# AdaLN block: convolutional token mixer, then routed mixture of experts

A Trainium2 kernel in Tile, and a series of changes to it. Each change is traced through the code, then its result is given.

Four sequences of 512 tokens pass through a generator, `sequence(b)`, in four segments that the driver interleaves: modulation and norms, convolution and projections, routing with scatter into DRAM tables, then weights and the shared expert. `experts(s)` runs own and overflow blocks over each table, `combine(b)` gathers and sums eight rows per token, and `dense(b)` is a fallback under `tc.If` when overflow blocks run out. Most `work` tiles come from `own`, which gives one slot per tag and parity of `b`. PSUM is split into `ps_m[0]`, `ps_m[1]`, `ps_x` and `ps_y` with two banks each. Data dependencies and slot releases are tracked automatically, and `behind` adds order-only edges on one engine.

## The inputs

The reference program's inputs, by name, type and shape:

~~~text
L0_attn_x: float32 [4, 512, 128]
L0_attn_norm_w: float32 [128]
L0_attn_in_w: float32 [512, 128]
L0_attn_in_b: float32 [512]
L0_attn_dwa_k: float32 [256, 1, 4]
L0_attn_dwa_b: float32 [256]
L0_attn_A: float32 [256, 16]
L0_attn_Bm: float32 [16, 256]
L0_attn_sym_k: float32 [256, 1, 9]
L0_attn_sym_b: float32 [256]
L0_attn_pw_w: float32 [256, 256]
L0_attn_pw_b: float32 [256]
L0_attn_ha_w: float32 [128, 256]
L0_attn_ha_b: float32 [128]
L0_attn_hb_w: float32 [128, 256]
L0_attn_hb_b: float32 [128]
L0_attn_fuse_w: float32 [256, 256]
L0_attn_fuse_b: float32 [256]
L0_attn_out_w: float32 [128, 256]
L0_attn_out_b: float32 [128]
L0_ffn_router_w: float32 [160, 128]
L0_ffn_expert_bias: float32 [160]
L0_ffn_w_gate: float32 [160, 64, 128]
L0_ffn_w_down: float32 [160, 128, 64]
L0_ffn_w_gate_shared: float32 [64, 128]
L0_ffn_w_down_shared: float32 [128, 64]
L0_c: float32 [4, 128]
L0_wmod: float32 [128, 768]
~~~

## The kernel

This version passes the check below.

~~~python
from contextlib import ExitStack, nullcontext
import concourse.bass as bass
import concourse.tile as tile
from concourse import mybir
from concourse._compat import with_exitstack
from concourse.bass import ds, ts
from concourse.masks import make_identity
F32 = mybir.dt.float32
BF16 = mybir.dt.bfloat16
I32 = mybir.dt.int32
U32 = mybir.dt.uint32
AF = mybir.ActivationFunctionType
ALU = mybir.AluOpType
AX = mybir.AxisListType
PSUM = bass.MemoryType.PSUM
P = 128
B, L, D = 4, 512, 128
DI, DS, DC = 256, 16, 4
KS = 2 * DC + 1
PAD = KS // 2
E, INTER, TOPK = 160, 64, 8
ROUTED_SCALE = 2.5
BLK = 64
NPAIR = E // 2
NOV = 56
GP = 8
OWN = E * BLK
ROWS = OWN + NOV * P
NGO = NPAIR // GP
NCH, ECH = 4, E // 4
JCH = ECH // 2
NT = L // P
MARK = 2.0**23
VECS = {}
MATS = {}
def _columns(table, widths):
    at = 0
    for name, n in widths:
        table[name] = slice(at, at + n)
        at += n
    return at
NVEC = _columns(
    VECS,
    [
        ("cT", B), ("norm_w", 1), ("in_b", 4), ("dwa_k", 2 * DC), ("dwa_b", 2), ("sym_k", 2 * KS),
        ("sym_b", 2), ("pw_b", 2), ("ha_b", 1), ("hb_b", 1), ("fuse_b", 2),
    ],
)
NMAT = _columns(
    MATS,
    [
        ("out_wT", 2 * D), ("router_wT", E), ("w_gsT", INTER), ("A", 2 * DS), ("BmT", 2 * DS),
        ("in_wT", 2 * DI), ("pw_w", 2 * DI), ("ha_wT", DI), ("hb_wT", DI),
        ("fuse_wT", 2 * DI),
    ],
)
NKEEP = MATS["BmT"].stop
@with_exitstack
def adaln_block(
    ctx: ExitStack, tc: tile.TileContext, x_rows, vecs, wmod, mats, lines, w_gd, w_dsT, w_ov, out_rows
):
    nc = tc.nc
    const = ctx.enter_context(tc.tile_pool(name="const", bufs=1))
    work = ctx.enter_context(tc.tile_pool(name="work", bufs=2))
    moe = ctx.enter_context(tc.tile_pool(name="moe", bufs=2))
    ps_m = [ctx.enter_context(tc.tile_pool(name=f"ps_m{i}", bufs=2, space=PSUM)) for i in range(2)]
    ps_x = ctx.enter_context(tc.tile_pool(name="ps_x", bufs=2, space=PSUM))
    ps_y = ctx.enter_context(tc.tile_pool(name="ps_y", bufs=2, space=PSUM))
    dram = ctx.enter_context(tc.tile_pool(name="dram", bufs=1, space=bass.MemoryType.DRAM))
    def rows_of(t, b):
        return t[ds(b * L, L), :].rearrange("(t p) f -> p t f", t=NT)
    def bank(i, name):
        return ps_m[i % 2].tile([P, 512], F32, tag="a", name=name)
    def tiles(ap):
        return ap.rearrange("p (t f) -> p t f", t=NT)
    def own(b, shape, dtype, tag, name):
        return work.tile(shape, dtype, tag=f"{tag}{b % 2}", name=f"{name}_{b}", bufs=1)
    def resident(g, shape, name):
        return const.tile(shape, F32, tag=f"w{g}", name=name)
    x_sb = [work.tile([P, NT, D], F32, tag="base", name=f"x{b}", bufs=B) for b in range(B)]
    vec = const.tile([P, NVEC], F32, name="vec")
    nc.sync.dma_start(vec, vecs)
    nc.sync.dma_start(x_sb[0], rows_of(x_rows, 0))
    early = resident(NGO - 2, [P, 2 * GP * P], "early")
    zero, silu_t, wmod_sb = early[:, 0 : 4 * D], early[:, ds(4 * D, 4 * D)], early[:, ds(8 * D, 6 * D)]
    nc.scalar.dma_start(wmod_sb, wmod)
    mat0 = resident(NGO - 1, [P, NMAT - NKEEP], "mat0")
    nc.sync.dma_start(mat0, mats[:, ds(NKEEP, NMAT - NKEEP)])
    mat = const.tile([P, NKEEP], F32, name="mat")
    nc.sync.dma_start(mat, mats[:, 0:NKEEP])
    line = own(1, [1, E + D], F32, "low", "line")
    nc.scalar.dma_start(line, lines)
    wds = const.tile([INTER, D], F32, name="wds")
    nc.scalar.dma_start(wds, w_dsT)
    nc.sync.dma_start(x_sb[1], rows_of(x_rows, 1))
    nc.vector.memset(zero, 0.0)
    tables, results = [], []
    for i in range(2):
        t = dram.tile([ROWS, D], F32, tag=f"table{i}", name=f"table{i}")
        tables.append(t)
        t = dram.tile([ROWS, D], F32, tag=f"result{i}", name=f"result{i}")
        results.append(t)
    def clear(i):
        nc.sync.dma_start(
            tables[i].rearrange("(p i r) f -> p i (r f)", p=P, r=4),
            zero.unsqueeze(1).to_broadcast([P, ROWS // P // 4, 4 * D]),
        )
    clear(0)
    for b in range(2, B):
        nc.sync.dma_start(x_sb[b], rows_of(x_rows, b))
    clear(1)
    def v(name, i=0):
        at = VECS[name].start + i
        return vec[:, at : at + 1]
    def m(name):
        at = MATS[name]
        if at.start < NKEEP:
            return mat[:, at]
        return mat0[:, at.start - NKEEP : at.stop - NKEEP]
    ident = const.tile([P, P], F32, name="ident")
    make_identity(nc, ident)
    ones_e = const.tile([P, E], F32, name="ones_e")
    nc.vector.memset(ones_e, 1.0)
    ones = ones_e[0:1, 0:P]
    minus_half = const.tile([P, NT], F32, name="minus_half")
    nc.vector.memset(minus_half, -0.5)
    epsilon = {}
    for eps in (1e-5, 1e-6):
        epsilon[eps] = const.tile([P, 1], F32, tag=f"eps{eps}", name=f"eps{len(epsilon)}")
        nc.vector.memset(epsilon[eps], eps)
    ones16 = const.tile([P, P], BF16, name="ones16")
    nc.vector.memset(ones16, 1.0)
    tri = const.tile([P, P], BF16, name="tri")
    nc.gpsimd.affine_select(
        out=tri, in_=ones16, compare_op=ALU.is_gt, fill=0.0, base=0, pattern=[[1, P]], channel_multiplier=-1
    )
    mark = const.tile([P, P], BF16, name="mark")
    nc.vector.tensor_scalar_mul(mark, ident, MARK)
    i_e = own(1, [P, E], I32, "s", "i_e")
    nc.gpsimd.iota(i_e, pattern=[[1, E]], base=0, channel_multiplier=0)
    i_q = const.tile([P, 1], I32, name="i_q")
    nc.gpsimd.iota(i_q, pattern=[[0, 1]], base=0, channel_multiplier=1)
    key_own = const.tile([P, E], F32, name="key_own")
    nc.vector.tensor_copy(key_own, i_e)
    far = const.tile([P, E], F32, name="far")
    nc.vector.tensor_scalar(far, key_own, -float(BLK), float(OWN - BLK), ALU.mult, ALU.add)
    nc.vector.tensor_scalar_mul(key_own, key_own, 2.0**15 + BLK)
    iota_q = const.tile([P, 1], F32, name="iota_q")
    nc.vector.tensor_copy(iota_q, i_q)
    short = const.tile([1, 2], I32, name="short")
    silu_c = const.tile([P, B], F32, name="silu_c")
    nc.scalar.activation(silu_c, vec[:, VECS["cT"]], AF.Silu)
    silu_t = silu_t.rearrange("p (b c) -> p b c", b=B)
    nc.vector.tensor_copy(silu_t, silu_c.unsqueeze(2).to_broadcast([P, B, P]))
    gb_tok = const.tile([P, B, D], F32, name="gb_tok")
    def away_from_zero(b, g):
        sign = own(b, [P, D], F32, "fm", "sign")
        nc.vector.tensor_scalar(sign, g, 0.0, 2.0, ALU.is_ge, ALU.mult)
        size = own(b, [P, D], F32, "s", "size")
        nc.vector.scalar_tensor_tensor(size, g, -1.0, g, ALU.mult, ALU.max)
        nc.vector.tensor_scalar_max(size, size, 0.25)
        nc.vector.scalar_tensor_tensor(g, sign, -1.0, size, ALU.add, ALU.mult)
    def modulation(b):
        mod = own(b, [P, 5, D], F32, "mod", "mod")
        for i in range(2):
            pm = bank(b, f"pm{b}_{i}")
            nc.tensor.matmul(pm[:, 0 : 3 * D], silu_t[:, b, :], wmod_sb[:, ds(i * 3 * D, 3 * D)], start=True, stop=True)
            n = (3 - i) * D
            nc.scalar.copy(mod[:, ds(3 * i, 3 - i), :].rearrange("p k f -> p (k f)"), pm[:, 0:n])
            if i:
                nc.scalar.copy(gb_tok[:, b, :], pm[:, ds(2 * D, D)])
            nc.vector.tensor_scalar_add(mod[:, 3 * i + 1, :], mod[:, 3 * i + 1, :], 1.0)
            away_from_zero(b, gb_tok[:, b, :] if i else mod[:, 2, :])
        return mod
    def wide(ap):
        return ap.unsqueeze(1).to_broadcast([P, NT, D])
    def inverse_root(early_norm, out, x, scale, eps):
        if early_norm:
            nc.vector.tensor_scalar(out, x, scale, eps, ALU.mult, ALU.add)
            nc.gpsimd.tensor_tensor(out, out, minus_half, ALU.pow)
        else:
            nc.scalar.activation(out, x, AF.Sqrt, bias=epsilon[eps], scale=scale)
            nc.vector.reciprocal(out, out)
    def normed(b, x, name):
        st = own(b, [P, NT, 6], F32, "st", f"st_{name}")
        mv = own(b, [P, NT, 2], F32, "mv", f"mv_{name}")
        with behind(b - 1, "conv") if name == "a" else nullcontext():
            for t in range(NT):
                nc.vector.bn_stats(st[:, t, :], x[:, t, :])
                nc.vector.bn_aggr(mv[:, t, :], st[:, t, :])
        rs = own(b, [P, NT], F32, "rs", f"rs_{name}")
        inverse_root(b == 0 or (b == 1 and name == "a"), rs, mv[:, :, 1], 1.0, 1e-5)
        off = own(b, [P, NT], F32, "off", f"off_{name}")
        nc.vector.scalar_tensor_tensor(off, mv[:, :, 0], -1.0, rs, ALU.mult, ALU.mult)
        u = own(b, [P, NT, D], F32, "u", f"u_{name}")
        for t in range(NT):
            if b == 0 and t % 2 == 0:
                nc.vector.tensor_scalar(
                    u[:, t, :], x[:, t, :], rs[:, t : t + 1], off[:, t : t + 1], ALU.mult, ALU.add
                )
            else:
                nc.scalar.activation(
                    u[:, t, :], x[:, t, :], AF.Identity, bias=off[:, t : t + 1], scale=rs[:, t : t + 1]
                )
        return u
    def keep_warm(n, t):
        pw = ps_x.tile([P, 512], F32, tag="x", name=f"pw_{t.name}")
        for _ in range(n):
            nc.tensor.matmul(pw[:, 0:256], ident, t.rearrange("p t f -> p (t f)")[:, 0:256], start=True, stop=True)
    ready, halves, keep, last = {}, {}, {}, {}
    def behind(b, what):
        return tc.issue_after(last[what, b].ins) if (what, b) in last else nullcontext()
    def behind_first(b, what):
        return behind(0, what) if b == 1 else nullcontext()
    def sequence(b):
        x = x_sb[b]
        with behind(b - 1, "conv"):
            mod = modulation(b)
        u = normed(b, x, "a")
        h = own(b, [P, NT, D], F32, "h", "h")
        nc.vector.tensor_mul(u, u, wide(mod[:, 1, :]))
        last["h", b] = nc.vector.tensor_add(h, u, wide(mod[:, 0, :]))
        if b == 0:
            keep_warm(6, h)
        ssq = own(b, [P, NT], F32, "ssq", "ssq")
        hn = own(b, [P, NT, D], F32, "u", "hn")
        for t in range(NT):
            nc.scalar.activation(hn[:, t, :], h[:, t, :], AF.Square, accum_out=ssq[:, t : t + 1])
        rr = own(b, [P, NT], F32, "rs", "rr")
        inverse_root(b < 2, rr, ssq, 1.0 / D, 1e-6)
        px = bank(b, f"px_h{b}")
        for t in range(NT):
            nc.scalar.activation(hn[:, t, :], h[:, t, :], AF.Copy, scale=rr[:, t : t + 1])
            nc.tensor.transpose(px[:, ts(t, P)], hn[:, t, :], ident)
        hf = own(b, [P, L], F32, "fm", "hf")
        nc.scalar.copy(hf, px)
        yield
        val = own(b, [P, 2, L + 2 * PAD], F32, "val", "val")
        nc.vector.memset(val[:, :, 0:PAD], 0.0)
        nc.vector.memset(val[:, :, PAD + L :], 0.0)
        low = own(b, [P, L], F32, "low", "low")
        nc.vector.memset(low[:, 0:2], 0.0)
        nc.vector.memset(low[:, L - 2 : L], 0.0)
        def spare(pool, tag, name):
            return pool.tile([P, 512], F32, tag=tag, name=name) if b < 2 else bank(b, name)
        def project(ph, o):
            nc.tensor.matmul(ph, in_wn[:, ts(o, P)], hf, start=True, stop=True)
            return ph
        gate = own(b, [P, 2, L], F32, "gate", "gate")
        with behind(b - 1, "out"):
            for c in (1, 0):
                ph = project(bank(b, f"ph{b}_{2 + c}"), 2 + c)
                nc.scalar.activation(val[:, c, PAD : PAD + L], ph, AF.Identity, bias=v("in_b", 2 + c))
        with behind_first(b, "rank"):
            for o in range(2):
                ph = project(spare(ps_x, "x", f"ph{b}_{o}"), o)
                nc.scalar.activation(gate[:, o, :], ph, AF.Sigmoid, bias=v("in_b", o))
        out_bg = own(b, [P, D], F32, "out_bg", "out_bg")
        nc.vector.tensor_mul(out_bg, out_bt, mod[:, 2, :])
        nc.vector.tensor_mul(h, h, wide(mod[:, 2, :]))
        out_wg = own(b, [P, 2, D], F32, "out_wg", "out_wg")
        nc.vector.tensor_mul(out_wg, out_wT, mod[:, 2, :].unsqueeze(1).to_broadcast([P, 2, D]))
        s = own(b, [P, 2, L], F32, "s", "s")
        pu = bank(b, f"pu{b}")
        with behind_first(b, "turned"):
            for c in range(2):
                nc.tensor.matmul(pu, taps[:, c, :], val[:, c, PAD : PAD + L], start=(c == 0), stop=(c == 1))
        for k in range(DC):
            at, to, n = ds(32 * k, 32), max(0, 1 - k), L - abs(k - 1)
            with behind_first(b, "prob"):
                nc.scalar.copy(low[at, to : to + n], pu[at, to + k - 1 : to + k - 1 + n])
        pc = spare(ps_y, "y", f"pc{b}")
        for k in range(KS):
            with behind_first(b, "turned" if k < 3 else "logits0" if k < 5 else "logits1"):
                nc.tensor.matmul(pc, dia[:, k, :], val[:, 0, k : k + L], start=(k == 0), stop=(k == KS - 1))
        with behind(b - 1, "h2"):
            nc.vector.tensor_scalar(s[:, 1, :], val[:, 1, 0:L], v("sym_k", KS), v("sym_b", 1), ALU.mult, ALU.add)
        for k in range(1, KS):
            with behind(b - 1, "h2" if k < 3 else "slots"):
                last["conv", b] = nc.vector.scalar_tensor_tensor(
                    s[:, 1, :], val[:, 1, k : k + L], v("sym_k", KS + k), s[:, 1, :], ALU.mult, ALU.add
                )
        nc.scalar.activation(s[:, 1, :], s[:, 1, :], AF.Silu)
        last["silu", b] = nc.scalar.activation(s[:, 0, :], pc, AF.Silu, bias=v("sym_b", 0))
        nc.vector.tensor_add(h, h, x)
        nc.vector.tensor_add(h, h, wide(out_bg))
        for o in range(2):
            py = bank(b, f"py{b}_{o}")
            with behind_first(b, "rank"):
                nc.tensor.matmul(py, w_low[:, ts(o, P)], low, start=True, stop=False)
            for c in (1, 0):
                nc.tensor.matmul(py, w_sym[:, c, ts(o, P)], s[:, c, :], start=False, stop=(c == 0))
            nc.vector.scalar_tensor_tensor(
                gate[:, o, :], py, bias_y[:, o : o + 1], gate[:, o, :], ALU.add, ALU.mult
            )
        po = tiles(bank(b, f"po{b}"))
        for t in range(NT):
            for c in range(2):
                last["out", b] = nc.tensor.matmul(
                    po[:, t, :], gate[:, c, ts(t, P)], out_wg[:, c, :], start=(c == 0), stop=(c == 1)
                )
        yield
        x1 = x
        nc.vector.tensor_add(x1, po, h)
        if b == 0:
            keep_warm(6, x1)
        u = normed(b, x1, "f")
        px = bank(b, f"px_g{b}")
        for t in range(NT):
            last["turned", b] = nc.tensor.transpose(px[:, ts(t, P)], u[:, t, :], ident)
        h2f = own(b, [P, L], F32, "fm", "h2f")
        shift, scale = mod_f[:, b : b + 1], mod_f[:, B + b : B + b + 1]
        if b == 0:
            nc.vector.tensor_scalar(h2f[:, 0 : L // 2], px[:, 0 : L // 2], scale, shift, ALU.mult, ALU.add)
            nc.scalar.activation(h2f[:, L // 2 :], px[:, L // 2 :], AF.Identity, bias=shift, scale=scale)
        else:
            nc.scalar.activation(h2f, px, AF.Identity, bias=shift, scale=scale)
        prob = own(b, [P, NT, E], F32, "s", "prob")
        for half in range(2):
            pl = bank(b, f"pl{b}_{half}")
            for i in range(2):
                t = 2 * half + i
                for part in range(3):
                    nc.tensor.matmul(
                        pl[:, ts(i, E)], ones16[0:1, :], bias_r[:, part, :], start=(part == 0), stop=False
                    )
                last[f"logits{half}", b] = nc.tensor.matmul(
                    pl[:, ts(i, E)], h2f[:, ts(t, P)], m("router_wT"), start=False, stop=True
                )
            last["prob", b] = nc.scalar.activation(
                prob[:, ds(2 * half, 2), :], pl[:, 0 : 2 * E].rearrange("p (i e) -> p i e", i=2), AF.Sigmoid
            )
        top = own(b, [P, NT, TOPK], F32, "top", "top")
        repl = own(b, [P, NT, E], F32, "gate", "repl")
        chosen = own(b, [P, NT, E], BF16, "out_wg", "chosen")
        for half in range(2):
            for t in (2 * half, 2 * half + 1):
                nc.vector.max(out=top[:, t, :], in_=prob[:, t, :])
                nc.vector.match_replace(
                    out=repl[:, t, :], in_to_replace=top[:, t, :], in_values=prob[:, t, :], imm_value=-1.0
                )
            at = ds(2 * half, 2)
            nc.vector.tensor_scalar(chosen[:, at, :], repl[:, at, :], 0.0, None, ALU.is_lt)
        h2 = own(b, [P, NT, D], F32, "h2", "h2")
        nc.vector.tensor_mul(u, u, wide(mod[:, 4, :]))
        last["h2", b] = nc.vector.tensor_add(h2, u, wide(mod[:, 3, :]))
        pn = bank(b, f"pn{b}")
        for t in range(NT):
            nc.tensor.matmul(pn[:, 0:E], ones16, chosen[:, t, :], start=(t == 0), stop=(t == NT - 1))
        n = pn[:, 0:E]
        ranks = own(b, [P, 6, E], F32, "val", "ranks")
        new, away = ranks[:, 4, :].bitcast(I32), ranks[:, 5 - b % 2, :]
        cum = ranks[:, 5, :] if b % 2 else own(b, [P, E], F32, "cum", "cum")
        if b % 2 == 0:
            nc.vector.tensor_single_scalar(new, n, P - 1.0 - BLK, ALU.add)
        else:
            was = halves[b // 2]
            nc.vector.scalar_tensor_tensor(new, n, P - 1.0 - BLK, was["cap"], ALU.add, ALU.subtract)
        nc.vector.tensor_single_scalar(new, new, 7, ALU.logical_shift_right)
        nc.vector.tensor_tensor_scan(
            cum, ones_e, new, 0.0 if b % 2 == 0 else was["cum"][:, E - 1 : E], ALU.mult, ALU.add
        )
        nc.vector.tensor_sub(away, cum, new)
        if b % 2:
            nc.vector.tensor_sub(away, away, was["new"])
        nc.vector.scalar_tensor_tensor(away, away, float(P), far, ALU.mult, ALU.add)
        if b % 2:
            nc.vector.tensor_sub(away, away, was["moved"])
        key_at = key_own if b % 2 == 0 else was["key"]
        keys = own(b, [P, NT, TOPK], F32, "keys", "keys")
        k2 = ranks[:, 0:4, :].rearrange("p (h i) e -> p h i e", h=2)
        for half in range(2):
            pr = spare(ps_y, "y", f"pr{b}_{half}")
            for i in range(2):
                t = 2 * half + i
                for q in range(t + 1):
                    nc.tensor.matmul(
                        pr[:, ts(i, E)], tri if q == t else ones16, chosen[:, q, :],
                        start=(q == 0), stop=False,
                    )
                last["rank", b] = nc.tensor.matmul(pr[:, ts(i, E)], mark, chosen[:, t, :], start=False, stop=True)
            rank = pr[:, 0 : 2 * E].rearrange("p (i e) -> p i e", i=2)
            k1 = k2[:, half, :, :]
            def both(ap):
                return ap.unsqueeze(1).to_broadcast([P, 2, E])
            if b % 2 == 0:
                nc.vector.scalar_tensor_tensor(k1, rank, MARK + BLK, both(away), ALU.is_ge, ALU.mult)
            else:
                nc.vector.scalar_tensor_tensor(k1, rank, -MARK - BLK, both(was["cap"]), ALU.add, ALU.is_ge)
                nc.vector.tensor_mul(k1, k1, both(away))
            nc.vector.tensor_add(k1, k1, rank)
            nc.vector.tensor_add(k1, k1, both(key_at))
            for i in range(2):
                nc.vector.max(out=keys[:, 2 * half + i, :], in_=k1[:, i, :])
        ikey = own(b, [P, NT, TOPK], I32, "ikey", "ikey")
        nc.vector.tensor_copy(ikey, keys)
        slot_in = own(b, [P, NT, TOPK], U32, "slot_in", "slot_in")
        last["slots", b] = nc.vector.tensor_single_scalar(slot_in, ikey.bitcast(U32), 0x7FFF, ALU.bitwise_and)
        pick = own(b, [P, NT, TOPK], U32, "keys", "pick")
        for t in range(NT):
            for k in range(TOPK):
                at = pick[:, t, k : k + 1]
                with behind(b, "scatter"):
                    last["pick", b] = nc.gpsimd.tensor_copy(at, slot_in[:, t, k : k + 1])
                last["scatter", b] = nc.gpsimd.indirect_dma_start(
                    out=tables[b // 2], out_offset=bass.IndirectOffsetOnAxis(ap=at, axis=0),
                    in_=h2[:, t, :], in_offset=None, bounds_check=ROWS - 1, oob_is_err=False,
                )
                ins = last["scatter", b].ins
                tc.declare_no_dep(ins, group=f"dispatch{b // 2}", reason="different rows")
                tc.add_to_no_dep_group(f"dispatch{b // 2}", ins)
        with behind(b, "slots"):
            if b % 2 == 0:
                newf = own(b, [P, E], F32, "newf", "newf")
                nc.vector.tensor_copy(newf, new)
                moved = own(b, [P, E], F32, "moved", "moved")
                nc.vector.scalar_tensor_tensor(moved, newf, 1.0, away, ALU.is_ge, ALU.mult)
                cap = own(b, [P, E], F32, "cap", "cap")
                nc.vector.scalar_tensor_tensor(cap, newf, float(P), n, ALU.mult, ALU.subtract)
                key1 = own(b, [P, E], F32, "key1", "key1")
                nc.vector.tensor_add(key1, key_own, moved)
                nc.vector.tensor_add(key1, key1, n)
                halves[b // 2] = {"cap": cap, "cum": cum, "new": newf, "moved": moved, "key": key1}
            else:
                junk = ranks[0:NOV, 0, :]
                eo = own(b, [NOV, 2], F32, "eo", "eo")
                for i, c in enumerate((was["cum"], cum)):
                    nc.vector.scalar_tensor_tensor(
                        junk, c[0:NOV, :], iota_q[0:NOV], ones_e[0:NOV, :], ALU.is_le, ALU.mult,
                        accum_out=eo[:, i : i + 1],
                    )
                nc.vector.scalar_tensor_tensor(eo[:, 0:1], eo[:, 0:1], float(E), eo[:, 0:1], ALU.is_lt, ALU.mult)
                nc.vector.tensor_add(eo[:, 0:1], eo[:, 0:1], eo[:, 1:2])
                peo = bank(b, f"peo{b}")
                nc.tensor.matmul(peo[0:1, 0:NOV], eo[:, 0:1], ident[0:NOV, 0:NOV], start=True, stop=True)
                eo_row = work.tile([1, NOV], I32, tag="eo_row", name=f"eo_row{b}", bufs=2)
                nc.vector.tensor_scalar_min(eo_row, peo[0:1, 0:NOV], float(E - 1))
                nc.vector.tensor_single_scalar(
                    short[:, b // 2 : b // 2 + 1], cum[0:1, E - 1 : E], float(NOV), ALU.is_gt
                )
                halves[b // 2]["eo_row"] = eo_row
        yield
        with behind(b + 1, "conv"):
            row = work.tile([P, NT, TOPK], U32, tag="row", name=f"row{b}", bufs=B)
            nc.vector.tensor_scalar_min(row, slot_in, ROWS - 1.0)
            bits = work.tile([P, 3, NT, TOPK], U32, tag="bits", name=f"bits{b}", bufs=1)
            nc.vector.tensor_scalar(bits[:, 0], row, 7, 7, ALU.logical_shift_right, ALU.bitwise_and)
            nc.vector.tensor_scalar(bits[:, 1], row, 7, 6, ALU.bitwise_and, ALU.logical_shift_left)
            nc.vector.tensor_scalar(bits[:, 2], row, 0x40, 3, ALU.bitwise_and, ALU.logical_shift_left)
            nc.vector.tensor_single_scalar(row, row, 0xFC38, ALU.bitwise_and)
            for i in range(3):
                nc.vector.tensor_tensor(row, row, bits[:, i], ALU.bitwise_or)
            ek = own(b, [P, NT, TOPK], I32, "ek", "ek")
            nc.vector.tensor_scalar(ek, ikey, 15, 0xFF, ALU.logical_shift_right, ALU.bitwise_and)
            idx = own(b, [P, NT, TOPK], U32, "idx", "idx")
            for t in range(NT):
                nc.vector.max_index(out=idx[:, t, :], in_max=top[:, t, :], in_values=prob[:, t, :])
            hit = own(b, [P, NT, TOPK, TOPK], F32, "val", "hit")
            def square(ap, axis):
                return ap.unsqueeze(axis).to_broadcast([P, NT, TOPK, TOPK])
            nc.vector.tensor_tensor(hit, square(ek, 3), square(idx, 2), ALU.is_equal)
            nc.vector.tensor_mul(hit, hit, square(top, 2))
            wk = work.tile([P, NT, TOPK], F32, tag="wk", name=f"wk{b}", bufs=B)
            nc.vector.tensor_reduce(wk, hit, AX.X, ALU.add)
            tot = own(b, [P, NT], F32, "tot", "tot")
            nc.vector.tensor_reduce(tot, top, AX.X, ALU.add)
            nc.vector.tensor_scalar_add(tot, tot, 1e-9)
            nc.vector.reciprocal(tot, tot)
            nc.vector.tensor_scalar_mul(tot, tot, ROUTED_SCALE)
            nc.vector.tensor_mul(wk, wk, tot.unsqueeze(2).to_broadcast([P, NT, TOPK]))
        ph = bank(b, f"phs{b}")
        with behind(b, "rank"):
            nc.tensor.matmul(ph[0:INTER, :], m("w_gsT"), h2f, start=True, stop=True)
        hs = own(b, [INTER, L], F32, "u", "hs")
        nc.scalar.activation(hs, ph[0:INTER, :], AF.Silu)
        pt = tiles(bank(b, f"psh{b}"))
        for t in range(NT):
            nc.tensor.matmul(pt[:, t, :], hs[:, ts(t, P)], wds, start=True, stop=True)
        shared = own(b, [P, NT, D], F32, "h", "shared")
        with behind(b + 1, "conv"):
            nc.vector.tensor_mul(shared, pt, wide(gb_tok[:, b, :]))
            nc.vector.tensor_add(x1, x1, shared)
        for name, t in (("h2", h2f), ("prob", prob)):
            kept = dram.tile(list(t.shape), F32, tag=f"{name}_kept{b}", name=f"{name}_kept{b}")
            with behind(b + 1, "silu"):
                nc.scalar.dma_start(kept, t)
            keep[name, b] = kept
        ready[b] = (row, wk, x1)
        yield
    def weights(g):
        w = resident(g, [P, GP, 2, P], f"w_g{g}")
        nc.sync.dma_start(w, w_gd[g, :, :].rearrange("p (j k i) -> p j k i", j=GP, k=2))
        return w
    def experts(s):
        table, result, eo_row = tables[s], results[s], halves[s]["eo_row"]
        def rows(t, g):
            return t[ds(g * GP * P, GP * P), :].rearrange("(p j) f -> p j f", j=GP)
        def turned(g):
            xg = moe.tile([P, GP, D], F32, tag="xg", name=f"xg{s}_{g}")
            nc.sync.dma_start(xg, rows(table, g))
            xs = moe.tile([P, GP, P], F32, tag="xs", name=f"xs{s}_{g}")
            for half in range(2):
                px = tiles(bank(0, f"px{s}_{g}_{half}"))
                for c in range(4):
                    nc.tensor.transpose(px[:, c, :], xg[:, 4 * half + c, :], ident)
                (nc.scalar.copy if s else nc.vector.tensor_copy)(xs[:, ds(4 * half, 4), :], px)
            return xs
        def outputs(g):
            if s and g % 2:
                return [tiles(bank(1, f"py{s}_{g}_{k}")) for k in range(2)]
            return [ps_y.tile([P, 4, D], F32, tag="y", name=f"py{s}_{g}_{k}") for k in range(2)]
        def store_rows(g, at, py):
            yg = moe.tile([P, GP, D], F32, tag="yg", name=f"yg{s}_{g}")
            nc.scalar.copy(at(yg, 0), py[0])
            (nc.scalar.copy if s else nc.vector.tensor_copy)(at(yg, 1), py[1])
            nc.scalar.dma_start(rows(result, g), yg)
        def own_blocks(g):
            w = w_pairs[g]
            xs = turned(g)
            ph = ps_x.tile([P, GP, BLK], F32, tag="x", name=f"ph{s}_{g}")
            for j in range(GP):
                for r in range(2):
                    nc.tensor.matmul(
                        ph[ds((r ^ (j & 1)) * INTER, INTER), j, :], w[:, j, 0, ds(r * INTER, INTER)],
                        xs[:, :, ds(16 * j + 8 * r, 8)], start=True, stop=True,
                    )
            h = moe.tile([P, GP, BLK], F32, tag="ho", name=f"h{s}_{g}")
            nc.scalar.activation(h, ph, AF.Silu)
            py = outputs(g)
            for j in range(GP):
                for r in range(2):
                    at = ds((r ^ (j & 1)) * INTER, INTER)
                    nc.tensor.matmul(
                        py[j & 1][ds(r * BLK, BLK), j // 2, :], h[at, j, :], w[at, j, 1, :], start=True, stop=True
                    )
            store_rows(g, lambda t, k: t[:, k::2, :], py)
        def overflow_blocks(g):
            ow = moe.tile([P, 4, 2, D + INTER], F32, tag="ow", name=f"ow{s}_{g}", bufs=2)
            with tc.manual_schedule(engines={mybir.EngineType.SP}):
                _, es = nc.values_load_multi_w_load_instructions(
                    eo_row[0:1, ts(g, GP)], engines=(mybir.EngineType.SP,), min_val=0, max_val=E - 1,
                    skip_runtime_bounds_check_because="a count of experts, at most E - 1 by a min",
                )
                for q in range(GP):
                    r, c = q // 4, q % 4
                    nc.sync.dma_start(
                        ow[:, c, r, :],
                        w_ov[ds(es[q], 1), :, ds(r * D, D + INTER)].rearrange("e p k -> p (e k)"),
                    )
            g += NGO
            xs = turned(g)
            ph = ps_x.tile([P, 4, P], F32, tag="x", name=f"ph{s}_{g}")
            for c in range(4):
                for r in range(2):
                    nc.tensor.matmul(
                        ph[ds(r * INTER, INTER), c, :], ow[:, c, r, ds((1 - r) * D, INTER)],
                        xs[:, :, ts(4 * r + c, 16)].rearrange("f i (k q) -> f k i q", k=2), start=True, stop=True,
                    )
            h = moe.tile([P, 4, P], F32, tag="ho", name=f"h{s}_{g}")
            nc.scalar.activation(h, ph, AF.Silu)
            py = outputs(g)
            for c in range(4):
                for r in range(2):
                    at = ds(r * INTER, INTER)
                    nc.tensor.matmul(py[r][:, c, :], h[at, c, :], ow[at, c, r, ds(r * INTER, D)], start=True, stop=True)
            store_rows(g, lambda t, r: t[:, ds(4 * r, 4), :], py)
        for g in range(NGO):
            own_blocks(g)
            if g >= NGO - NOV // GP:
                overflow_blocks(g - NGO + NOV // GP)
    def combine(b):
        slot, wk, base = ready[b]
        out_sb = own(b, [P, NT, D], F32, "u" if b < 2 else "h", "out_sb")
        pick = own(b, [P, NT, TOPK], U32, "keys", "pick_y")
        for t in range(NT):
            yk = own(t, [P, TOPK, D], F32, "s" if t < 2 else "gate", f"yk{b}_{t}")
            acc = out_sb[:, t, :]
            for k in range(TOPK):
                at = slot[:, t, k : k + 1]
                if b < 2:
                    at = pick[:, t, k : k + 1]
                    with behind(b, "fetch"):
                        last["pick_y", b] = nc.gpsimd.tensor_copy(at, slot[:, t, k : k + 1])
                last["fetch", b] = nc.gpsimd.indirect_dma_start(
                    out=yk[:, k, :], out_offset=None, in_=results[b // 2],
                    in_offset=bass.IndirectOffsetOnAxis(ap=at, axis=0),
                )
                if k == 0:
                    nc.vector.tensor_scalar_mul(acc, yk[:, 0, :], wk[:, t, 0:1])
                else:
                    nc.vector.scalar_tensor_tensor(acc, yk[:, k, :], wk[:, t, k : k + 1], acc, ALU.mult, ALU.add)
            nc.vector.tensor_mul(acc, acc, gb_tok[:, b, :])
            nc.vector.tensor_add(acc, acc, base[:, t, :])
        return out_sb
    def dense(b):
        h2f = own(0, [P, L], F32, "fm", f"h2_d{b}")
        prob = own(0, [P, NT, E], F32, "val", f"prob_d{b}")
        for name, t in (("h2", h2f), ("prob", prob)):
            nc.sync.dma_start(t, keep[name, b])
        comb = own(1, [P, NT, E], F32, "val", f"comb_d{b}")
        tot = own(0, [P, NT], F32, "tot", f"tot_d{b}")
        for t in range(NT):
            top = own(0, [P, TOPK], F32, "top", f"top_d{b}_{t}")
            nc.vector.max(out=top, in_=prob[:, t, :])
            nc.vector.match_replace(
                out=comb[:, t, :], in_to_replace=top, in_values=prob[:, t, :], imm_value=-1.0
            )
            nc.vector.tensor_reduce(tot[:, t : t + 1], top, AX.X, ALU.add)
        nc.vector.scalar_tensor_tensor(comb, comb, 0.0, prob, ALU.is_lt, ALU.mult)
        nc.vector.tensor_scalar_add(tot, tot, 1e-9)
        nc.vector.reciprocal(tot, tot)
        nc.vector.tensor_scalar_mul(tot, tot, ROUTED_SCALE)
        nc.vector.tensor_mul(comb, comb, tot.unsqueeze(2).to_broadcast([P, NT, E]))
        parts = own(0, [P, NT, NCH, 3, ECH], BF16, "s", f"parts_d{b}")
        comb4 = comb.rearrange("p t (c e) -> p t c e", c=NCH)
        for part in range(3):
            nc.vector.tensor_copy(parts[:, :, :, part, :], comb4)
            if part < 2:
                nc.vector.tensor_sub(comb4, comb4, parts[:, :, :, part, :])
        combT = own(0, [3 * ECH, NCH, L], BF16, "gate", f"combT_d{b}")
        for c in range(NCH):
            pt = ps_m[0].tile([P, L], BF16, tag="a", name=f"pt_d{b}_{c}")
            for t in range(NT):
                nc.tensor.transpose(
                    pt[0 : 3 * ECH, ts(t, P)], parts[:, t, c, :, :].rearrange("p k e -> p (k e)"), ident16
                )
            nc.vector.tensor_copy(combT[:, c, :], pt[0 : 3 * ECH, :])
        acc = ps_x.tile([P, 512], F32, tag="x", name=f"acc_d{b}")
        for j in range(NPAIR):
            w = w_pairs[j // GP]
            ph = bank(1, f"ph_d{b}_{j}")
            for r in range(2):
                at = ds((r ^ (j & 1)) * INTER, INTER)
                nc.tensor.matmul(ph[at, :], w[:, j % GP, 0, ds(r * INTER, INTER)], h2f, start=True, stop=True)
            pb = ps_y.tile([P, 512], F32, tag="y", name=f"pb_d{b}_{j}")
            nc.tensor.matmul(pb, sel[:, j % JCH, :], combT[:, j // JCH, :], start=True, stop=True)
            hs = moe.tile([P, L], F32, tag="xs", name=f"hs_d{b}_{j}")
            nc.scalar.activation(hs, ph, AF.Silu)
            nc.vector.tensor_mul(hs, hs, pb)
            nc.tensor.matmul(acc, w[:, j % GP, 1, :], hs, start=(j == 0), stop=(j == NPAIR - 1))
        res = own(0, [P, L], F32, "u", f"res_d{b}")
        nc.vector.tensor_copy(res, acc)
        pt = tiles(bank(0, f"pr_d{b}"))
        for t in range(NT):
            nc.tensor.transpose(pt[:, t, :], res[:, ts(t, P)], ident)
        out_sb = own(0, [P, NT, D], F32, "h", f"out_d{b}")
        nc.vector.tensor_mul(out_sb, pt, wide(gb_tok[:, b, :]))
        nc.vector.tensor_add(out_sb, out_sb, ready[b][2])
        nc.sync.dma_start(rows_of(out_rows, b), out_sb)
    parts = [sequence(b) for b in range(B)]
    w_pairs = [weights(g) for g in range(NGO - 2)]
    next(parts[0])
    pm = bank(1, "pm_f")
    for i in range(2):
        nc.tensor.matmul(pm[:, ds(i * B, B)], wmod_sb[:, ds((3 + i) * D, D)], silu_c, start=True, stop=True)
    mod_f = const.tile([P, 2 * B], F32, name="mod_f")
    nc.vector.tensor_copy(mod_f, pm[:, 0 : 2 * B])
    nc.vector.tensor_scalar_add(mod_f[:, B:], mod_f[:, B:], 1.0)
    BmT = m("BmT").rearrange("p (c s) -> p c s", c=2)
    A = m("A").rearrange("p (c s) -> p c s", c=2)
    pw_w = m("pw_w").rearrange("p (c d) -> p c d", c=2)
    ha_wT = m("ha_wT").rearrange("p (c f) -> p c f", c=2)
    hb_wT = m("hb_wT").rearrange("p (c f) -> p c f", c=2)
    fuse_wT = m("fuse_wT").rearrange("p (c o) -> p c o", c=2)
    out_wT = m("out_wT").rearrange("p (c o) -> p c o", c=2)
    bias_r = const.tile([1, 3, E], BF16, name="bias_r")
    for part in range(3):
        nc.vector.tensor_copy(bias_r[:, part, :], line[:, 0:E])
        if part < 2:
            nc.vector.tensor_sub(line[:, 0:E], line[:, 0:E], bias_r[:, part, :])
    pf = bank(1, "pf0")
    nc.tensor.matmul(pf[:, 0:D], ones, line[:, E : E + D], start=True, stop=True)
    out_bt = const.tile([P, D], F32, name="out_bt")
    nc.vector.tensor_copy(out_bt, pf[:, 0:D])
    in_wn = const.tile([P, 2 * DI], F32, name="in_wn")
    nc.vector.tensor_scalar_mul(in_wn, m("in_wT"), v("norm_w"))
    taps = const.tile([P, 2, P], F32, name="taps")
    nc.vector.memset(taps, 0.0)
    for c in range(2):
        for k in range(DC):
            nc.vector.tensor_scalar_mul(taps[:, c, ds(32 * k, DS)], A[:, c, :], v("dwa_k", c * DC + k))
    dia = const.tile([P, KS, P], F32, name="dia")
    for k in range(KS):
        nc.vector.tensor_scalar_mul(dia[:, k, :], ident, v("sym_k", k))
    with behind(0, "h"):
        pf = bank(1, "pf")
        for c in range(2):
            nc.tensor.matmul(pf[:, 0:DS], ha_wT[:, c, :], BmT[:, c, :], start=(c == 0), stop=(c == 1))
        g1 = own(1, [P, DC, 32], F32, "h", "g1")
        nc.vector.memset(g1, 0.0)
        nc.vector.tensor_copy(g1[:, :, 0:DS], pf[:, 0:DS].unsqueeze(1).to_broadcast([P, DC, DS]))
        pf = bank(1, "pf2")
        for c in range(2):
            nc.tensor.matmul(pf[:, 0:DI], hb_wT[:, c, :], pw_w[:, c, :], start=(c == 0), stop=(c == 1))
        hpw = own(1, [P, DI], F32, "gate", "hpw")
        nc.vector.tensor_copy(hpw, pf[:, 0:DI])
        pf = bank(1, "pf3")
        for c in range(2):
            nc.tensor.matmul(pf[:, 0:1], hb_wT[:, c, :], v("pw_b", c), start=(c == 0), stop=(c == 1))
        bias_b = const.tile([P, 1], F32, name="bias_b")
        nc.vector.tensor_add(bias_b, pf[:, 0:1], v("hb_b"))
        pf = bank(1, "pf4")
        nc.tensor.matmul(pf[:, 0:DI], g1.rearrange("p k s -> p (k s)"), fuse_wT[:, 0, :], start=True, stop=True)
        w_low = const.tile([P, DI], F32, name="w_low")
        nc.vector.tensor_copy(w_low, pf[:, 0:DI])
        w_sym = const.tile([P, 2, DI], F32, name="w_sym")
        for c in range(2):
            pf = bank(1, f"pf5_{c}")
            nc.tensor.matmul(pf[:, 0:DI], hpw[:, ts(c, P)], fuse_wT[:, 1, :], start=True, stop=True)
            nc.vector.tensor_copy(w_sym[:, c, :], pf[:, 0:DI])
        pf = bank(1, "pf7")
        for c in range(2):
            nc.tensor.matmul(pf[0:DS, 0:1], A[:, c, :], v("dwa_b", c), start=(c == 0), stop=(c == 1))
        bias_l = const.tile([DS, 1], F32, name="bias_l")
        nc.vector.tensor_copy(bias_l, pf[0:DS, 0:1])
        bias_y = const.tile([P, 2], F32, name="bias_y")
        for c in range(2):
            pf = bank(1, f"pf6_{c}")
            nc.tensor.matmul(pf[:, 0:1], fuse_wT[:, 0, ts(c, P)], v("ha_b"), start=True, stop=False)
            nc.tensor.matmul(pf[:, 0:1], w_low[0:DS, ts(c, P)], bias_l, start=False, stop=False)
            nc.tensor.matmul(pf[:, 0:1], fuse_wT[:, 1, ts(c, P)], bias_b, start=False, stop=True)
            nc.vector.tensor_add(bias_y[:, c : c + 1], pf[:, 0:1], v("fuse_b", c))
    for b in range(B):
        if b:
            next(parts[b])
        next(parts[b])
        if b:
            next(parts[b - 1])
        next(parts[b])
    next(parts[B - 1])
    w_pairs += [weights(g) for g in (NGO - 2, NGO - 1)]
    experts(0)
    outs = [combine(b) for b in range(2)]
    experts(1)
    outs += [combine(b) for b in range(2, B)]
    for b in range(B):
        nc.sync.dma_start(rows_of(out_rows, b), outs[b])
    flags = [nc.values_load(short[0:1, s : s + 1], min_val=0, max_val=1) for s in range(2)]
    with tc.If(flags[0] + flags[1] > 0):
        ident16 = own(1, [P, P], BF16, "u", "ident16")
        nc.vector.tensor_copy(ident16, ident)
        sel = moe.tile([3 * ECH, JCH, P], BF16, tag="ow", name="sel", bufs=2)
        nc.gpsimd.memset(sel, 0.0)
        sel4 = sel.rearrange("p (j k) (e r) -> p j k e r", k=2, e=2)
        for part in range(3):
            for odd in range(2):
                at = sel4[:, :, odd, :, :]
                nc.gpsimd.affine_select(
                    out=at, in_=at, compare_op=ALU.not_equal, fill=1.0, base=-part * ECH - 3 * odd,
                    pattern=[[-4, JCH // 2], [1 if odd else -1, 2], [0, INTER]], channel_multiplier=1,
                )
        for b in range(B):
            dense(b)
def kernel(**inputs):
    import numpy as np
    import concourse.bacc as bacc
    from concourse.bass_utils import run_bass_kernel_spmd
    a = {k[3:].removeprefix("attn_").removeprefix("ffn_"): np.asarray(v) for k, v in inputs.items()}
    def col(v, n):
        return v.reshape(n, P, -1).transpose(1, 0, 2).reshape(P, -1)
    vec = {
        "cT": a["c"].T, "norm_w": col(a["norm_w"], 1), "in_b": col(a["in_b"], 4),
        "dwa_k": col(a["dwa_k"], 2), "dwa_b": col(a["dwa_b"], 2), "sym_k": col(a["sym_k"], 2),
        "sym_b": col(a["sym_b"], 2), "pw_b": col(a["pw_b"], 2), "ha_b": col(a["ha_b"], 1),
        "hb_b": col(a["hb_b"], 1), "fuse_b": col(a["fuse_b"], 2),
    }
    mats = {
        "in_wT": a["in_w"].T, "A": col(a["A"], 2), "BmT": col(a["Bm"].T, 2), "pw_w": col(a["pw_w"], 2),
        "ha_wT": col(a["ha_w"].T, 2), "hb_wT": col(a["hb_w"].T, 2), "fuse_wT": col(a["fuse_w"].T, 2),
        "out_wT": col(a["out_w"].T, 2), "router_wT": a["router_w"].T, "w_gsT": a["w_gate_shared"].T,
    }
    w_g, w_d = a["w_gate"].transpose(0, 2, 1), a["w_down"].transpose(0, 2, 1)
    w_gd = np.stack([w_g.reshape(NPAIR, 2, D, INTER).transpose(0, 2, 1, 3).reshape(NPAIR, P, P),
                     w_d.reshape(NPAIR, P, D)], axis=2)
    w_gd[1::2, :, 1, :] = w_gd[1::2, :, 1, :].reshape(-1, 2, INTER, D)[:, ::-1].reshape(-1, P, D)
    w_d2 = np.tile(w_d, (1, 2, 1))
    arrays = {
        "x": a["x"].reshape(B * L, D),
        "vecs": np.concatenate([vec[k] for k in VECS], axis=1),
        "wmod": a["wmod"],
        "mats": np.concatenate([mats[k] for k in MATS], axis=1),
        "lines": np.concatenate([a["expert_bias"], a["out_b"]])[None, :],
        "w_gd": w_gd.reshape(NGO, GP, P, 2 * P).transpose(0, 2, 1, 3).reshape(NGO, P, GP * 2 * P),
        "w_dsT": a["w_down_shared"].T,
        "w_ov": np.concatenate([w_d2, w_g, w_d2], axis=2),
    }
    arrays = {f"in_{k}": np.ascontiguousarray(v) for k, v in arrays.items()}
    nc = bacc.Bacc("TRN2", target_bir_lowering=False, num_devices=1)
    args = [
        nc.dram_tensor(k, v.shape, mybir.dt.from_np(v.dtype), kind="ExternalInput").ap()
        for k, v in arrays.items()
    ]
    args.append(nc.dram_tensor("out", (B * L, D), F32, kind="ExternalOutput").ap())
    with tile.TileContext(nc, schedule_with_timeline_sim=True) as tc:
        adaln_block(tc, *args)
    r = run_bass_kernel_spmd(nc, [arrays], core_ids=[0])
    return np.asarray(r.results[0]["out"]).reshape(B, L, D)
~~~

## The check

Each version is built for the chip and then run in the instruction-level simulator with its race detector on. The run must end, and the outputs must be finite and agree with the reference within bounds. A version can fail by a data race (a PSUM bank conflict among them), a semaphore race, a deadlock, NaN or inf, wrong values, a read of memory that it has not written, or a refusal by the build. The simulator fills memory that was never written with NaN and refuses most reads of bytes that still belong to an earlier tile. Tile gives a tile its slot at its first write; tiles of one tag take their slots in the order in which the code first writes them, while other ready work may be reordered; a deadlock over slots is found when the kernel is built.

## Change 1, to the kernel above

~~~diff
--- before.py
+++ after.py
@@ -286,8 +286,7 @@
         nc.vector.tensor_add(h, h, wide(out_bg))
         for o in range(2):
             py = bank(b, f"py{b}_{o}")
-            with behind_first(b, "rank"):
-                nc.tensor.matmul(py, w_low[:, ts(o, P)], low, start=True, stop=False)
+            nc.tensor.matmul(py, w_low[:, ts(o, P)], low, start=True, stop=False)
             for c in (1, 0):
                 nc.tensor.matmul(py, w_sym[:, c, ts(o, P)], s[:, c, :], start=False, stop=(c == 0))
             nc.vector.scalar_tensor_tensor(
~~~

The change drops the `behind_first(b, "rank")` block from the matmul of `w_low` and `low` that opens each `py` accumulation, so that for `b == 1` it no longer queues behind sequence 0's rank matmuls. Two things are to be checked: whether every copy into `low` still lands before that matmul reads it, and whether `pu`, `py` and `po` obtain their `ps_m` slots without a circular wait.

`low` has six writers: two VectorE memsets over columns 0:2 and 510:512, and four `nc.scalar.copy` calls, one per 32 partitions. The copies cover columns 1 to 511, 0 to 511, 0 to 510 and 0 to 509, and each missed column lies under a memset. The matmul's read of `low` is a tracked read-after-write with its own waits. The dropped edge ordered only TensorE's queue.

For `b == 1` every `bank` tile lies in `ps_m[1]`, two slots, first written in this segment in the order `ph1_3`, `ph1_2`, `pu1`, `py1_0`, `py1_1`, `po1`. `py1_0` takes the slot that `ph1_2` leaves after its copy into `val`, and `py1_1` that of `pu1` after the copies into `low`. `py1_0` stays open until `s` is complete, and that convolution stands behind sequence 0's "slots".

Sequence 0 reaches "slots" with `pl0_0`, `pl0_1` and `pn0` in `ps_m[0]` and its rank tiles in `ps_y`, ahead of `pc1` there. No wait there leads back to sequence 1's tiles in `ps_m[1]`, and `po1` follows when the gating frees `py1_0`.

Verdict: it passes the check.

Result: the version passed the check.

## Change 2, to the kernel above

~~~diff
--- before.py
+++ after.py
@@ -267,12 +267,13 @@
                 nc.tensor.matmul(pu, taps[:, c, :], val[:, c, PAD : PAD + L], start=(c == 0), stop=(c == 1))
         for k in range(DC):
             at, to, n = ds(32 * k, 32), max(0, 1 - k), L - abs(k - 1)
-            with behind_first(b, "prob"):
+            with behind(b - 1, "prob"):
                 nc.scalar.copy(low[at, to : to + n], pu[at, to + k - 1 : to + k - 1 + n])
         pc = spare(ps_y, "y", f"pc{b}")
-        for k in range(KS):
-            with behind_first(b, "turned" if k < 3 else "logits0" if k < 5 else "logits1"):
-                nc.tensor.matmul(pc, dia[:, k, :], val[:, 0, k : k + L], start=(k == 0), stop=(k == KS - 1))
+        npe = KS if b else KS - 4
+        for k in range(npe):
+            with behind(b - 1, "turned" if k < 3 else "logits0" if k < 5 else "logits1"):
+                nc.tensor.matmul(pc, dia[:, k, :], val[:, 0, k : k + L], start=(k == 0), stop=(k == npe - 1))
         with behind(b - 1, "h2"):
             nc.vector.tensor_scalar(s[:, 1, :], val[:, 1, 0:L], v("sym_k", KS), v("sym_b", 1), ALU.mult, ALU.add)
         for k in range(1, KS):
@@ -281,12 +282,17 @@
                     s[:, 1, :], val[:, 1, k : k + L], v("sym_k", KS + k), s[:, 1, :], ALU.mult, ALU.add
                 )
         nc.scalar.activation(s[:, 1, :], s[:, 1, :], AF.Silu)
-        last["silu", b] = nc.scalar.activation(s[:, 0, :], pc, AF.Silu, bias=v("sym_b", 0))
-        nc.vector.tensor_add(h, h, x)
-        nc.vector.tensor_add(h, h, wide(out_bg))
+        if b == 0:
+            for k in range(npe, KS):
+                nc.vector.scalar_tensor_tensor(
+                    s[:, 0, :], val[:, 0, k : k + L], v("sym_k", k), pc if k == npe else s[:, 0, :], ALU.mult, ALU.add
+                )
+        last["silu", b] = nc.scalar.activation(s[:, 0, :], s[:, 0, :] if b == 0 else pc, AF.Silu, bias=v("sym_b", 0))
+        if b == 0:
+            nc.scalar.activation(silu_c, silu_c, AF.Sigmoid)
         for o in range(2):
             py = bank(b, f"py{b}_{o}")
-            with behind_first(b, "rank"):
+            with behind(b - 1, "rank"):
                 nc.tensor.matmul(py, w_low[:, ts(o, P)], low, start=True, stop=False)
             for c in (1, 0):
                 nc.tensor.matmul(py, w_sym[:, c, ts(o, P)], s[:, c, :], start=False, stop=(c == 0))
@@ -330,7 +336,7 @@
             last["prob", b] = nc.scalar.activation(
                 prob[:, ds(2 * half, 2), :], pl[:, 0 : 2 * E].rearrange("p (i e) -> p i e", i=2), AF.Sigmoid
             )
-        top = own(b, [P, NT, TOPK], F32, "top", "top")
+        top = work.tile([P, NT, TOPK], F32, tag="top", name=f"top{b}", bufs=B)
         repl = own(b, [P, NT, E], F32, "gate", "repl")
         chosen = own(b, [P, NT, E], BF16, "out_wg", "chosen")
         for half in range(2):
~~~

The change moves four of sequence 0's convolution taps from TensorE to VectorE, extends ordering edges to later sequences, overwrites `silu_c`, removes two additions into `h`, and gives `top` four slots. Two things are to be checked: whether every reader of `silu_c` precedes its overwrite by the Sigmoid, and whether `h` holds every term that `x1` needs at `nc.vector.tensor_add(x1, po, h)`.

`silu_c` has two readers besides the Sigmoid itself: the `tensor_copy` into `silu_t` and the `pm_f` matmuls. Both stand in the code before the loop moves `parts[0]` past its first `yield`, where the Sigmoid overwrites `silu_c`. The tracked write-after-read orders them, so this place holds.

`h` holds the modulated input times `mod[:, 2, :]` when `nc.vector.tensor_add(x1, po, h)` reads it. No line adds `x` or `wide(out_bg)` for any `b`, so `x1` loses the residual and the output bias. Those are wrong values, which only a run can show.

The build ends before any run, on SBUF. `top` took `top0` and `top1`, 128 bytes each. It now takes four slots of 128, and `dense` keeps `top0` with 32, so `work` grows by 288 to 69,504 bytes per partition. `const` takes 102,624 and `moe` 40,960, together 213,088. By the Trainium skill's page "SBUF — State Buffer", 224 KiB less 16 KiB of scratch leaves 212,992. `moe`, opened after the other two, does not fit.

Verdict: the build refuses it.

Result: the version was refused by the build.

~~~text
ValueError: Not enough space for pool "moe" with 40 kb per partition, max_allocated=0 in MemoryType.SB. There was 39.75 kb per partition left
  Pool allocated at kernel.py:65
  line 801, in kernel: adaln_block(tc, *args)
~~~

## Change 3, to the kernel above

~~~diff
--- before.py
+++ after.py
@@ -273,10 +273,10 @@
         for k in range(KS):
             with behind_first(b, "turned" if k < 3 else "logits0" if k < 5 else "logits1"):
                 nc.tensor.matmul(pc, dia[:, k, :], val[:, 0, k : k + L], start=(k == 0), stop=(k == KS - 1))
-        with behind(b - 1, "h2"):
+        with behind_first(b, "h2"):
             nc.vector.tensor_scalar(s[:, 1, :], val[:, 1, 0:L], v("sym_k", KS), v("sym_b", 1), ALU.mult, ALU.add)
         for k in range(1, KS):
-            with behind(b - 1, "h2" if k < 3 else "slots"):
+            with behind_first(b, "h2" if k < 3 else "slots"):
                 last["conv", b] = nc.vector.scalar_tensor_tensor(
                     s[:, 1, :], val[:, 1, k : k + L], v("sym_k", KS + k), s[:, 1, :], ALU.mult, ALU.add
                 )
@@ -422,7 +422,7 @@
                 nc.vector.tensor_add(key1, key1, n)
                 halves[b // 2] = {"cap": cap, "cum": cum, "new": newf, "moved": moved, "key": key1}
             else:
-                junk = ranks[0:NOV, 0, :]
+                junk = own(b, [NOV, E], F32, "val", "junk")
                 eo = own(b, [NOV, 2], F32, "eo", "eo")
                 for i, c in enumerate((was["cum"], cum)):
                     nc.vector.scalar_tensor_tensor(
@@ -443,7 +443,7 @@
         with behind(b + 1, "conv"):
             row = work.tile([P, NT, TOPK], U32, tag="row", name=f"row{b}", bufs=B)
             nc.vector.tensor_scalar_min(row, slot_in, ROWS - 1.0)
-            bits = work.tile([P, 3, NT, TOPK], U32, tag="bits", name=f"bits{b}", bufs=1)
+            bits = own(b, [P, 3, NT, TOPK], U32, "bits", "bits")
             nc.vector.tensor_scalar(bits[:, 0], row, 7, 7, ALU.logical_shift_right, ALU.bitwise_and)
             nc.vector.tensor_scalar(bits[:, 1], row, 7, 6, ALU.bitwise_and, ALU.logical_shift_left)
             nc.vector.tensor_scalar(bits[:, 2], row, 0x40, 3, ALU.bitwise_and, ALU.logical_shift_left)
@@ -469,8 +469,7 @@
             nc.vector.tensor_scalar_mul(tot, tot, ROUTED_SCALE)
             nc.vector.tensor_mul(wk, wk, tot.unsqueeze(2).to_broadcast([P, NT, TOPK]))
         ph = bank(b, f"phs{b}")
-        with behind(b, "rank"):
-            nc.tensor.matmul(ph[0:INTER, :], m("w_gsT"), h2f, start=True, stop=True)
+        nc.tensor.matmul(ph[0:INTER, :], m("w_gsT"), h2f, start=True, stop=True)
         hs = own(b, [INTER, L], F32, "u", "hs")
         nc.scalar.activation(hs, ph[0:INTER, :], AF.Silu)
         pt = tiles(bank(b, f"psh{b}"))
@@ -571,24 +570,17 @@
     def combine(b):
         slot, wk, base = ready[b]
         out_sb = own(b, [P, NT, D], F32, "u" if b < 2 else "h", "out_sb")
-        pick = own(b, [P, NT, TOPK], U32, "keys", "pick_y")
         for t in range(NT):
             yk = own(t, [P, TOPK, D], F32, "s" if t < 2 else "gate", f"yk{b}_{t}")
+            for k in range(TOPK):
+                nc.gpsimd.indirect_dma_start(
+                    out=yk[:, k, :], out_offset=None, in_=results[b // 2],
+                    in_offset=bass.IndirectOffsetOnAxis(ap=slot[:, t, k : k + 1], axis=0),
+                )
             acc = out_sb[:, t, :]
-            for k in range(TOPK):
-                at = slot[:, t, k : k + 1]
-                if b < 2:
-                    at = pick[:, t, k : k + 1]
-                    with behind(b, "fetch"):
-                        last["pick_y", b] = nc.gpsimd.tensor_copy(at, slot[:, t, k : k + 1])
-                last["fetch", b] = nc.gpsimd.indirect_dma_start(
-                    out=yk[:, k, :], out_offset=None, in_=results[b // 2],
-                    in_offset=bass.IndirectOffsetOnAxis(ap=at, axis=0),
-                )
-                if k == 0:
-                    nc.vector.tensor_scalar_mul(acc, yk[:, 0, :], wk[:, t, 0:1])
-                else:
-                    nc.vector.scalar_tensor_tensor(acc, yk[:, k, :], wk[:, t, k : k + 1], acc, ALU.mult, ALU.add)
+            nc.vector.tensor_scalar_mul(acc, yk[:, 0, :], wk[:, t, 0:1])
+            for k in range(1, TOPK):
+                nc.vector.scalar_tensor_tensor(acc, yk[:, k, :], wk[:, t, k : k + 1], acc, ALU.mult, ALU.add)
             nc.vector.tensor_mul(acc, acc, gb_tok[:, b, :])
             nc.vector.tensor_add(acc, acc, base[:, t, :])
         return out_sb
~~~

The change limits the convolution's ordering edges to `b == 1`, frees the `phs` matmul, splits `bits` by parity, gives `junk` its own "val" tile, and gathers directly through `slot`. Two things are to be checked: whether the convolution's `val` and `s` slots stay free of circular waits without those edges, and whether `junk` can obtain its slot given the remaining reads of `cum` in `ranks`.

`val` and `s` have one slot per parity, so sequence `b` waits for `hit` and `prob` of sequence `b - 2`. Their last readers stand behind "conv" and "silu" of `b - 1`. Each wait leads to a lower sequence, and the dropped edges were order-only, so no circle forms there.

`junk` now needs the one slot of `val1`, which `ranks` holds. For odd `b`, `cum` is `ranks[:, 5, :]`, and the loop's second pass reads it while writing `junk`. `ranks` is released after that pass, which follows the first pass, which waits for the slot. This circle belongs to the schedule, made on leaving `TileContext`.

The pools are sized earlier, when `adaln_block` closes them. `bits` was one slot of 3 x 4 x 8 x 4 = 384 bytes and becomes `bits0` and `bits1`, so `work` grows from 69,216 to 69,600 bytes per partition. `const` takes 102,624 and `moe` 40,960, together 213,184. By the Trainium skill's page "SBUF — State Buffer", about 208 KiB are usable, and `moe` is refused first.

Verdict: the build refuses it.

Result: the version was refused by the build.

~~~text
ValueError: Not enough space for pool "moe" with 40 kb per partition, max_allocated=0 in MemoryType.SB. There was 39.65625 kb per partition left
  Pool allocated at kernel.py:65
  line 787, in kernel: adaln_block(tc, *args)
~~~

## Change 4, to the kernel above

~~~diff
--- before.py
+++ after.py
@@ -688,12 +688,12 @@
             nc.tensor.matmul(pf[:, 0:DS], ha_wT[:, c, :], BmT[:, c, :], start=(c == 0), stop=(c == 1))
         g1 = own(1, [P, DC, 32], F32, "h", "g1")
         nc.vector.memset(g1, 0.0)
-        nc.vector.tensor_copy(g1[:, :, 0:DS], pf[:, 0:DS].unsqueeze(1).to_broadcast([P, DC, DS]))
+        nc.scalar.copy(g1[:, :, 0:DS], pf[:, 0:DS].unsqueeze(1).to_broadcast([P, DC, DS]))
         pf = bank(1, "pf2")
         for c in range(2):
             nc.tensor.matmul(pf[:, 0:DI], hb_wT[:, c, :], pw_w[:, c, :], start=(c == 0), stop=(c == 1))
         hpw = own(1, [P, DI], F32, "gate", "hpw")
-        nc.vector.tensor_copy(hpw, pf[:, 0:DI])
+        nc.scalar.copy(hpw, pf[:, 0:DI])
         pf = bank(1, "pf3")
         for c in range(2):
             nc.tensor.matmul(pf[:, 0:1], hb_wT[:, c, :], v("pw_b", c), start=(c == 0), stop=(c == 1))
~~~

The change moves the copies out of `pf` into `g1` and `hpw` from VectorE to ScalarE. Two things are to be checked: whether the VectorE memset of `g1`, the ScalarE copy and the `pf4` matmul stay in that order across engines, and whether the `pf` slots in `ps_m[1]` are released without a cycle when `behind(0, "h")` adds no edge to the ScalarE copies.

`g1` has two writers and one reader. The VectorE memset writes all 4 x 32 columns, the ScalarE copy writes the first 16 of each 32, and the `pf4` matmul reads all 128. Memset and copy overlap on 64 columns, a tracked write-after-write, and the matmul's read depends on both. Each pair crosses engines and is ordered by semaphores, so the zeros land before the copy, and both before the matmul.

`ps_m[1]` has two slots, taken in the order `pf`, `pf2`, `pf3`, `pf4`. The copies into `g1` and `hpw` free the slots of `pf` and `pf2`, from which `pf3` and `pf4` follow. The copy into `hpw` needs only `pf2` and tag `gate1`, whose first user it is.

The copy into `g1` needs `pf` and the memset, which stands behind sequence 0's addition into `h`. The ScalarE activations that build `u` for that addition are therefore predecessors of the copy and precede it in ScalarE's queue. That addition's modulation uses `ps_m[0]`, so it waits for no `pf` slot.

Verdict: it passes the check.

Result: the version passed the check.

## Change 5, to the kernel above

~~~diff
--- before.py
+++ after.py
@@ -469,8 +469,7 @@
             nc.vector.tensor_scalar_mul(tot, tot, ROUTED_SCALE)
             nc.vector.tensor_mul(wk, wk, tot.unsqueeze(2).to_broadcast([P, NT, TOPK]))
         ph = bank(b, f"phs{b}")
-        with behind(b, "rank"):
-            nc.tensor.matmul(ph[0:INTER, :], m("w_gsT"), h2f, start=True, stop=True)
+        nc.tensor.matmul(ph[0:INTER, :], m("w_gsT"), h2f, start=True, stop=True)
         hs = own(b, [INTER, L], F32, "u", "hs")
         nc.scalar.activation(hs, ph[0:INTER, :], AF.Silu)
         pt = tiles(bank(b, f"psh{b}"))
~~~

The change removes the `behind(b, "rank")` block around the shared expert's first matmul, so the write of `ph` from `h2f` no longer queues behind that sequence's rank matmuls. Two things are to be checked: whether `h2f` is complete and still owns its slot when the matmul reads it, and whether `pn`, `peo`, `phs` and `psh` receive their `ps_m` slots without a circular wait on TensorE.

`h2f` is written for `b == 0` by VectorE in columns 0 to 255 and ScalarE in 256 to 511, otherwise by one ScalarE activation. The `phs` matmul waits for these writers through its tracked read-after-write. For `b < 2` the next tile in its one-slot tag is `sign` of sequence `b + 2`, whose first write waits until the router matmuls, `phs` and the copy to `kept` have read `h2f`.

`ps_m[b % 2]` has two slots, taken in code order. For odd `b`, `peo` comes before `phs`, and its `eo` stands behind "slots", so after the rank matmuls. For `b == 2`, `phs2` follows `pr2_0` and `pr2_1` in the same tag, and `pn2` is held until `key1`, behind "slots".

Only sequence 0 can move. `phs0` takes a slot that the Sigmoids into `prob` have freed, while `pn0` holds the other. Its rank matmuls use `ps_y` and wait for neither. `psh0` follows once `hs` is written, and its reader waits for sequence 1's convolution, which uses no bank of `ps_m[0]`.

Verdict: it passes the check.

Result: the version passed the check.
